# Graph edge messages with LayerNorm, summed per node, then residual LayerNorm

A Trainium2 kernel in Tile, and a series of changes to it. Each change is traced through the code, then its result is given.

The kernel takes the edge tiles in `PIECES` pieces, forms the edge rows on TensorE, and scatters them by indirect DMA into one DRAM buffer `sorted_d[s]` per split, grouped by pairs of source blocks. `places` counts the edges of each block in `room[s]` and gives every edge a row; `clear` fills the rows of a pair that may stay empty. `Pairs` items load a pair's rows, add the block's features by one-hot products, normalise and clip them, and sum them through the single PSUM slot of `pa` into `acc`; the list `FLOW` fixes at which step each item does what. The last split is handled by `Unit`, which also ends the residual LayerNorm and stores the output. Tile derives the semaphores from the accesses, manual dependences tie scatters to products, and counts that do not fit are collected in `bad`.

## The inputs

The reference program's inputs, by name, type and shape:

~~~text
x: float32 [6250, 128]
src: int32 [100000]
dst: int32 [100000]
edge_attr_128: float32 [100000, 128]
L0_gnn_W: float32 [384, 128]
L0_gnn_b: float32 [128]
L0_gnn_gamma: float32 [128]
L0_gnn_beta: float32 [128]
~~~

## The kernel

This version passes the check below. Parts that the changes do not touch are left out, as marked.

~~~python
from contextlib import ExitStack
import concourse.bass as bass
import concourse.tile as tile
from concourse import mybir
from concourse._compat import with_exitstack
from concourse.masks import make_identity
F32 = mybir.dt.float32
BF16 = mybir.dt.bfloat16
F16 = mybir.dt.float16
I32 = mybir.dt.int32
AF = mybir.ActivationFunctionType
ALU = mybir.AluOpType
AX = mybir.AxisListType
P = 128
D = 128
LN_EPS = 1e-5
N = 6250
E = 100000
TILES = 782
LAST = E - (TILES - 1) * P
NB, BN = 50, 125
RUN = 8
NPAD = 6400
PT = 4
WN = 42
TABLES = [(0, 512), (0, 1536), (0, NPAD)]
PIECES = 196
TABLE_FROM = [0, 13, 45, PIECES]
HALF = PIECES // 2
BANKS = {"hp": 2, "sel": 3, "tr": 1}
SPLITS = [(172, 4, 320, [4, 8, 12, 24, 44, 40, 40]),
          (172, 4, 320, [44, 44, 44, 40]),
          (127, 3, 192, [43, 42, 42]),
          (82, 2, 128, [42, 40]),
          (82, 2, 128, [42, 40]),
          (37, 1, 48, [37]),
          (37, 1, 48, [37]),
          (37, 1, 48, [37]),
          (36, 1, 48, [36])]
EARLY = 22
FIRST_PIECES = 4
TMAX = 44
BY_PE = 6
DIRECT = 3
FIRST = 48
FN = 4
PG = 7
PG_AT = 192
XG = 4
ROW = 132
ACW = 130
MAGIC = 12582912.0
BIG = 1.0e4
TINY = 1.0e-12
def first_tiles():
    out = [0]
    for n, _, _, _ in SPLITS:
        out.append(out[-1] + n)
    assert out[-1] == TILES
    return out
def dram_ap(t, offset, ap):
    return bass.AP(tensor=t.tensor, offset=t.offset + offset, ap=ap)
def col_bc(t, n):
    return t.unsqueeze(2).to_broadcast([t.shape[0], t.shape[1], n])
def row_bc(t, n):
    return t.unsqueeze(1).to_broadcast([t.shape[0], n, t.shape[1]])
def flat(t):
    return t.rearrange("p t d -> p (t d)")
def fast_path(ctx, tc, io, bad_d, found):
    nc = tc.nc
    first_tile = first_tiles()
    const = ctx.enter_context(tc.tile_pool(name="const", bufs=1))
    dram = ctx.enter_context(tc.tile_pool(name="dram", bufs=1, space=bass.MemoryType.DRAM))
    psum = ctx.enter_context(tc.tile_pool(name="psum", bufs=1, space=bass.MemoryType.PSUM))
    xb_d = [dram.tile([3, hi - lo, D], BF16, name=f"xb_d{k}") for k, (lo, hi) in enumerate(TABLES)]
    written = mybir.DependencyInfo(mybir.DependencyClass.Sync, mybir.DependencyReason.DATA)
    done = []
    def pe(i, cost=1):
        done.append((i.ins, cost))
        return i
    drel_d = dram.tile([PIECES, PT * P], BF16, name="drel_d")
    sorted_d = [dram.tile([NB * k * P + n * P, ROW], F32, name=f"sorted{s}")
                for s, (n, k, _, _) in enumerate(SPLITS)]
    tabs = ctx.enter_context(tc.tile_pool(name="tabs", bufs=1))
    place_pool = ctx.enter_context(tc.tile_pool(name="place", bufs=1))
    edge = ctx.enter_context(tc.tile_pool(name="edge", bufs=2))
    early = ExitStack()
    setup = early.enter_context(tc.tile_pool(name="setup", bufs=1))
    proj_pool = early.enter_context(tc.tile_pool(name="proj", bufs=2))
    xT_of = {}
    def load_x(g, k):
        xT = proj_pool.tile([P, XG * P], F32, name="xT", bufs=3)
        n = min(XG * P, (NPAD, TABLES[1][1])[k] - g * XG * P)
        nc.sync.dma_start(xT[:, :n], io[("xT", "xN")[k]][:, g * XG * P:g * XG * P + n])
        xT_of[g, k] = xT
    n0 = FIRST
    b_bc = const.tile([P, D], F32, name="b_bc")
    gamma_bc = const.tile([P, D], F32, name="gamma_bc")
    beta_bc = const.tile([P, D], F32, name="beta_bc")
    w3 = const.tile([P, 3, D], F32, name="w3")
    w_in = io["W"].rearrange("(k p) d -> p k d", p=P)
    src_i = setup.tile([P, TILES], I32, name="src_i")
    dst_i = setup.tile([HALF, 2, PT * P], I32, name="dst_i")
    base_i = setup.tile([1, PIECES], I32, name="base_i")
    dst0_i = setup.tile([1, BY_PE, PT * P], I32, name="dst0_i")
    DG = 2
    held = {}
    def edge_feats(q):
        t0 = q * PT
        g = min(DG, PIECES - q)
        eT = edge.tile([P, DG * PT * P], F32, name="eT", bufs=3)
# ... lines 112 to 115 left out
    eps = const.tile([P, 1], F32, name="eps")
# ... lines 117 to 120 left out
    gamma_r = const.tile([1, D], F32, name="gamma_r")
    x0 = setup.tile([P, P], F32, name="x0")
# ... lines 123 to 125 left out
    nc.sync.dma_start(x0, io["x0"])
    def first_dst(queue, h0, h1):
        queue.dma_start(dst0_i[:, h0:h1, :],
                        dram_ap(io["dstC"], h0 * PT * P,
                                [[BY_PE * PT * P, 1], [PT * P, h1 - h0], [1, PT * P]]))
    first_dst(nc.scalar, 0, DIRECT)
    warm = const.tile([P, 1], F32, name="warm")
# ... lines 133 to 142 left out
    def late_loads(*rows):
        for v, t in rows:
            nc.scalar.dma_start(t, dram_ap(io[v], 0, [[0, P], [1, D]]))
    iota_i = const.tile([P, P], I32, name="iota_i")
    nc.gpsimd.iota(iota_i, pattern=[[1, P]], base=0, channel_multiplier=0)
    part_i = const.tile([P, 1], I32, name="part_i")
    nc.gpsimd.iota(part_i, pattern=[[1, 1]], base=0, channel_multiplier=1)
    ident = const.tile([P, P], F32, name="ident")
    make_identity(nc, ident)
    spare_i = setup.tile([P, TMAX], I32, name="spare_i")
    nc.gpsimd.iota(spare_i, pattern=[[P, TMAX]], base=0, channel_multiplier=1)
    ones_h = const.tile([P, P], BF16, name="ones_h")
    nc.vector.memset(ones_h, 1.0)
    iota_row = const.tile([P, P], F32, name="iota_row")
    beside_t = psum.tile([P, 512], F32, name="beside")
    beside, counts = beside_t[:, :PG_AT], beside_t[:, PG_AT:]
    iota_p, zero_p, at = beside[:, 0:P], beside[:, P:P + 1], beside[:, P + 8:P + 8 + NB]
    part = const.tile([P, 1], F32, name="part")
    before = const.tile([P, P], BF16, name="before")
    ident_h = const.tile([P, P], BF16, name="ident_h")
    ident_f16 = const.tile([P, P], F16, name="ident_f16")
    twice_f16 = const.tile([P, P], F16, name="twice_f16")
    minus_f16 = const.tile([P, P], F16, name="minus_f16")
    minus_h = const.tile([P, P], BF16, name="minus_h")
    spare = const.tile([P, TMAX], F32, name="spare")
    part_w = const.tile([P, 1], F32, name="part_w")
    over_w = const.tile([P, 2], F32, name="over_w")
# ... lines 170 to 186 left out
    def late_constants():
        for r in rooms[1:]:
            nc.vector.memset(r, -1.0)
        nc.vector.tensor_scalar(minus_f16, ident, -1.0, None, op0=ALU.mult)
        nc.vector.tensor_scalar(twice_f16, ident, 2.0, None, op0=ALU.mult)
    empty = const.tile([P, RUN, ROW], F32, name="empty")
    none = const.tile([P, 2], F32, name="none")
    nc.vector.memset(none[:, 0:1], 0.0)
    nc.vector.memset(none[:, 1:2], 200.0)
    def clean():
        nc.scalar.copy(flat(empty), none[:, 0:1].to_broadcast([P, RUN * ROW]))
        nc.scalar.copy(empty[:, :, D], none[:, 1:2].to_broadcast([P, RUN]))
    def clear(s, p0, n, queue):
        _, k, f, _ = SPLITS[s]
        parts = 2 * (k * P - f) // RUN
        return queue.dma_start(
            dram_ap(sorted_d[s], 2 * (p0 * k * P + f) * ROW,
                    [[RUN * ROW, parts], [2 * k * P * ROW, n], [1, RUN * ROW]]),
            row_bc(flat(empty[:parts, :, :]), n))
    sgn = const.tile([P, D], F32, name="sgn")
    wsum = const.tile([P, 4], F32, name="wsum")
    wmean = const.tile([P, 4], F32, name="wmean")
    w = const.tile([P, 3, D], F32, name="w")
    bias = const.tile([P, D], F32, name="bias")
    sgn_r = const.tile([1, D], BF16, name="sgn_r")
    minus_one = const.tile([P, 1], F32, name="minus_one")
    nc.vector.memset(minus_one, -1.0)
    def signs():
        nc.vector.tensor_scalar(sgn_r, gamma_r, 0.0, 2.0, op0=ALU.is_ge, op1=ALU.mult)
        spread = psum.tile([P, 512], F32, name="pa")[:, :D]
        nc.tensor.matmul(spread, ones_h[0:1, :], sgn_r, start=True, stop=True)
        nc.scalar.activation(sgn, spread, AF.Identity, bias=minus_one)
    def weights(j0, j1):
        nc.vector.tensor_reduce(wsum[:, j0:j1], w3[:, j0:j1, :], axis=AX.X, op=ALU.add)
# ... lines 221 to 224 left out
    def weight_means(j):
        junk = setup.tile([P, D], F32, name=f"junk{j}")
        nc.scalar.activation(junk, w3[:, j, :], AF.Identity, scale=1.0 / D,
                             accum_out=wmean[:, j:j + 1])
    def weights_less(j):
        nc.gpsimd.tensor_tensor(w[:, j, :], w3[:, j, :], wmean[:, j:j + 1].to_broadcast([P, D]),
                                op=ALU.subtract)
        nc.gpsimd.tensor_tensor(w[:, j, :], w[:, j, :], sgn, op=ALU.mult)
    xb0 = setup.tile([P, 3, D], BF16, name="xb0")
    def first_rows():
        ps = psum.tile([P, XG, P], F32, name="tr", bufs=BANKS["tr"])[:, 0, :]
# ... lines 236 to 244 left out
    def biases():
        nc.vector.tensor_reduce(wsum[:, 3:4], b_bc.unsqueeze(1), axis=AX.X, op=ALU.add)
        nc.vector.tensor_scalar(wmean[:, 3:4], wsum[:, 3:4], 1.0 / D, None, op0=ALU.mult)
        nc.vector.scalar_tensor_tensor(bias, b_bc, wmean[:, 3:4], sgn, op0=ALU.subtract,
                                       op1=ALU.mult)
    bkt = const.tile([P, TILES], F32, name="bkt")
    bkt_h = const.tile([P, TILES], BF16, name="bkt_h")
    sloc = const.tile([P, TILES], F32, name="sloc")
    src_f = setup.tile([P, TILES], F32, name="src_f")
# ... lines 254 to 270 left out
    def source_places(t0, t1, c):
# ... lines 272 to 274 left out
        for s, (_, k, _, _) in enumerate(SPLITS):
            u0, u1 = max(t0, first_tile[s]), min(t1, first_tile[s + 1])
# ... lines 277 to 280 left out
        if t1 == TILES:
            for p0 in range(LAST, P, 32):
                nc.vector.memset(bkt_h[p0:p0 + 32, TILES - 1:TILES], 99.0)
    bad = const.tile([P, 8], F32, name="bad")
    nc.vector.memset(bad, 0.0)
    ones_f = const.tile([P, 1], F32, name="ones_f")
    nc.vector.memset(ones_f, 1.0)
    drel = setup.tile([HALF, 2, PT * P], BF16, name="drel")
    minus0 = setup.tile([HALF, 2], F32, name="minus0")
    drel0 = setup.tile([1, BY_PE, PT * P], BF16, name="drel0")
    minus00 = setup.tile([1, BY_PE], F32, name="minus00")
    def first_windows(h0, h1):
        for h in range(h0, h1):
# ... lines 294 to 298 left out
            nc.scalar.activation(drel0[:, h, :], dst0_i[:, h, :], AF.Identity,
                                 bias=minus00[:, h:h + 1])
    def windows():
        nc.scalar.mul(minus0, dst_i[:, :, 0], -1.0)
        for h in range(2):
            nc.scalar.activation(drel[:, h, :], dst_i[:, h, :], AF.Identity,
                                 bias=minus0[:, h:h + 1])
        nc.scalar.dma_start(drel_d.rearrange("(p h) e -> p (h e)", h=2), flat(drel))
    def check_windows():
        ends = setup.tile([HALF, 2, 2], F32, name="ends")
# ... lines 309 to 322 left out
    base_f = setup.tile([1, PIECES], F32, name="base_f")
    base_t = setup.tile([1, PIECES], F32, name="base_t")
    base_c = const.tile([1, PIECES], I32, name="base_c")
# ... lines 326 to 335 left out
    def check_bases():
        nc.vector.tensor_tensor(base_t, base_t, base_f, op=ALU.not_equal)
        nc.vector.tensor_reduce(bad[0:1, 3:4], base_t.unsqueeze(1), axis=AX.X, op=ALU.add)
    xa = tabs.tile([P, NB, 3 * D], BF16, name="xa")
    acc = tabs.tile([P, NB, ACW], F32, name="acc")
    n_proj = [-(-NB // XG), TABLES[1][1] // (XG * P)]
    n_banks = 0
    def store_part(xb_t, i):
        nc.sync.dma_start(dram_ap(xb_d[0], i * TABLES[0][1] * D, [[XG * D, P], [1, XG * D]]),
                          flat(xb_t[:, i]))
    def project(g, k):
# ... lines 347 to 352 left out
        ps = psum.tile([P, XG, P], F32, name=name, bufs=BANKS[name])
# ... lines 354 to 362 left out
        else:
            xb_t = proj_pool.tile([P, 3, XG, D], BF16, name="xb", bufs=4)
# ... lines 365 to 394 left out
    rooms = [const.tile([P, NB], F32, name=f"room{s}") for s in range(4)]
    room = [rooms[s % 4] for s in range(len(SPLITS))]
    place_i = const.tile([P, TILES], I32, name="place_i")
    nc.vector.memset(room[0], -1.0)
    def places(s, t0, T):
        cap = SPLITS[s][1] * P
        oh = place_pool.tile([P, NB, TMAX], BF16, name="oh")
        sc = place_pool.tile([P, NB, TMAX], F16, name="sc")
        far = place_pool.tile([P, NB, TMAX], F16, name="far")
# ... lines 404 to 419 left out
        end = place_pool.tile([P, NB + 1], F32, name="end")
        nc.vector.memset(end[:, 0:1], 0.0)
        nc.vector.tensor_copy(end[:, 1:], sc_v[:, :, T - 1])
        cnt = place_pool.tile([P, NB], BF16, name="cnt")
# ... lines 424 to 441 left out
        pos_t = place_pool.tile([P, TMAX], F32, name="pos")
# ... lines 443 to 447 left out
        else:
# ... lines 449 to 464 left out
            yield
            nc.vector.tensor_reduce(pos, sums[:, :PG * T].rearrange("p (g t) -> p t g", g=PG),
                                    axis=AX.X, op=ALU.add)
        place = place_pool.tile([P, TMAX], F32, name="place")
# ... lines 469 to 475 left out
        other = place_pool.tile([P, TMAX], F32, name="other")
# ... lines 477 to 482 left out
        if t0 == 0:
            nc.vector.tensor_tensor(room[s], room[s], ps[:, NB:2 * NB], op=ALU.add)
        yield
    def check_early():
        n = place_pool.tile([P, NB], F32, name="n_edges")
        nc.vector.tensor_scalar(n, room[0], SPLITS[0][2] - 0.5, None, op0=ALU.is_gt)
        nc.vector.tensor_reduce(bad[:, 4:5], n.unsqueeze(1), axis=AX.X, op=ALU.max)
    def check_room(s):
        for s, r in [(s, room[s])]:
            _, k, f, _ = SPLITS[s]
            n = place_pool.tile([P, NB], F32, name="n_edges")
            nc.vector.tensor_scalar(n, r, 1.0, None, op0=ALU.add)
            lo = place_pool.tile([P, NB], F32, name="lo")
            nc.vector.tensor_scalar(lo, n, float(f), None, op0=ALU.is_lt)
            nc.vector.scalar_tensor_tensor(lo, n, float(k * P), lo, op0=ALU.is_gt, op1=ALU.add)
            red = place_pool.tile([P, 1], F32, name="red")
            nc.vector.tensor_reduce(red, lo.unsqueeze(1), axis=AX.X, op=ALU.max)
            nc.vector.tensor_tensor(bad[:, 2:3], bad[:, 2:3], red, op=ALU.add)
            if s + 4 < len(SPLITS):
                nc.vector.memset(r, -1.0)
    def flags():
        found.append(nc.values_load(
            bad_d[0:1, 0:1], min_val=0, max_val=1 << 20,
            skip_runtime_bounds_check_because="a sum of small counts"))
    def all_checks():
        nc.tensor.matmul(counts[0:1, 0:8], ones_f, bad, start=True, stop=True)
        bad_n = const.tile([1, 1], F32, name="bad_n")
        nc.vector.tensor_reduce(bad_n, counts[0:1, 0:8].unsqueeze(1), axis=AX.X, op=ALU.add)
        nc.vector.tensor_copy(bad_d, bad_n)
    HS, HG = 9, 3
    hs_of = [const.tile([P, HG * PT, ROW], F32, name=f"hs{i}") for i in range(HS // HG)]
    for h in hs_of:
        nc.gpsimd.memset(h[:, :, D:ROW], 0.0)
    hs_all = [h[:, i * PT:(i + 1) * PT, :] for h in hs_of for i in range(HG)]
    def fill(q, n):
        r, t0 = q % HS, q * PT
        m = min(n * PT, TILES - t0)
        j = r % HG * PT
        nc.scalar.copy(hs_of[r // HG][:, j:j + m, D], sloc[:, t0:t0 + m])
    def edge_loads(q):
        if q % DG or q >= PIECES:
            return
        t0 = q * PT
        g = min(DG, PIECES - q)
        if ("eT", q // DG) not in held:
            edge_feats(q)
        db = edge.tile([P, DG * PT * P], BF16, name="db", bufs=3)
        if q >= BY_PE:
            c1 = g * PT * P
            nc.sync.dma_start(
                db[:, :c1], dram_ap(drel_d, t0 * P, [[0, P], [1, c1]]))
        held[q // DG] = (held.pop(("eT", q // DG)), db)
    def edge_window(q):
# ... lines 536 to 541 left out
        win = edge.tile([P, D], BF16, name="win", bufs=6)
# ... lines 543 to 545 left out
    def hot_row(q):
        db = psum.tile([P, PT * P], F32, name="sel", bufs=BANKS["sel"])
        nc.tensor.matmul(db, ones_h[0:1, :], drel0[0:1, q, :], start=True, stop=True)
        held["spread", q] = db
    def row_copy(q):
        row = setup.tile([P, PT * P], BF16, name="row", bufs=3)
        nc.scalar.copy(row, held.pop(("spread", q)))
        held["row", q] = row
    def edge_hot(q):
# ... lines 555 to 561 left out
        oh = edge.tile([P, PT * P], BF16, name="ohd", bufs=3)
# ... lines 563 to 565 left out
    def edges(s, q):
        for _ in edge_parts(q):
            pass
    def edge_parts(q):
# ... lines 570 to 573 left out
        hp = psum.tile([P, PT, P], F32, name="hp", bufs=2)
# ... lines 575 to 592 left out
    def split_of(t):
        return sum(t >= x for x in first_tile[1:])
# ... lines 595 to 603 left out
    TIE = (12, 195)
    waiting = []
    def scatters(n, tied):
# ... lines 607 to 612 left out
        for k, (s, q, j) in enumerate(waiting[:n]):
# ... lines 614 to 620 left out
            if "ready" in held:
                tc.add_manual_dep(i.ins, held.pop("ready").ins.name, written, reason="rows are out")
            if tied:
                tc.add_manual_dep(i.ins, at[k].name, written, reason="rows behind products")
# ... lines 625 to 631 left out
    def open_late():
        early.close()
        late["blk"] = ctx.enter_context(tc.tile_pool(name="blk", bufs=2))
        late["fin"] = ctx.enter_context(tc.tile_pool(name="fin", bufs=2))
        late["turn"] = 0
        late["msg"] = [late["blk"].tile([P, KMAX, ACW], F32, name=f"msg{i}", bufs=1)
# ... lines 638 to 640 left out
        for _ in range(BANKS["sel"]):
            sel = psum.tile([P, PT, P], F32, name="sel", bufs=BANKS["sel"])
            nc.tensor.matmul(flat(sel), ones_h, row_bc(ones_h, PT), start=True, stop=True)
    KMAX = 2 * max(k for _, k, _, _ in SPLITS)
    MS = 2
    cut = const.tile([P, D], F32, name="cut")
    g2 = const.tile([P, D], F32, name="g2")
    beta2 = const.tile([P, D], F32, name="beta2")
    rg = const.tile([P, D], F32, name="rg")
    part_of = const.tile([P, 1], F32, name="part_of")
# ... lines 651 to 662 left out
    AB = 4
    n_xs = -(-NB // AB)
    def acc_load(i):
        b0, m = i * AB, min(AB, NB - i * AB)
        nc.sync.dma_start(acc[:, b0:b0 + m, 0:D],
                          io["xblk"][:, b0 * D:(b0 + m) * D].rearrange("p (b d) -> p b d", d=D))
    def acc_scale(i0, i1):
        if i0 == 0:
            nc.vector.memset(acc[:, :, D:ACW], 0.0)
            late["rg"] = psum.tile([P, PT, P], F32, name="sel", bufs=BANKS["sel"])[:, 0, :]
# ... lines 673 to 678 left out
    def load_pairs(s, p, n):
        k = 2 * SPLITS[s][1]
        rows = late["blk"].tile([P, KMAX, ROW], F32, name="hl", bufs=4)
        for i in range(n):
            nc.sync.dma_start(flat(rows[:, i * k:(i + 1) * k, :]),
                              dram_ap(sorted_d[s], (p + i) * k * P * ROW,
                                      [[k * ROW, P], [1, k * ROW]]))
        loaded[s, p] = rows
    class Pairs:
# ... lines 688 to 694 left out
        def block(self, j):
            return 2 * (self.p + j // self.kp) + j % 2
        def ones(self):
            blk, k = late["blk"], self.k
            self.hl = loaded.pop((self.s, self.p))
            self.ohe = blk.tile([P, KMAX, P], F32, name="ohe", bufs=4)
            nc.vector.tensor_tensor(self.ohe[:, :k, :],
                                    self.hl[:, :k, D:D + 1].to_broadcast([P, k, P]),
                                    row_bc(iota_p, k), op=ALU.is_equal)
        def turn(self):
            self.ohn = late["blk"].tile([P, KMAX, P], BF16, name="ohn", bufs=2)
            half = self.ohe.bitcast(BF16)
            for j0, m in [(0, self.k)]:
                tr = psum.tile([P, PT, P], F32, name="tr", bufs=BANKS["tr"]).bitcast(BF16)
                tr = tr.rearrange("p t (h d) -> p (t h) d", h=2)
                for j in range(m):
                    pe(nc.tensor.transpose(tr[:, j, :], half[:, j0 + j, 1::2], ident_h))
                self.tr = tr
        def turned(self):
            nc.scalar.copy(self.ohn[:, :self.k, :], self.tr[:, :self.k, :])
        def seed(self, g):
            j0, m = self.groups[g]
            self.sel[g] = psum.tile([P, PT, P], F32, name="sel", bufs=BANKS["sel"])
            nc.scalar.copy(self.sel[g][:, :m, :], self.hl[:, j0:j0 + m, 0:D])
        def pick(self, g):
            j0, m = self.groups[g]
            if g in self.sel:
                sel = self.sel[g]
            else:
                name = "hp" if (g + self.p * len(self.groups)) % 2 else "sel"
                sel = psum.tile([P, PT, P], F32, name=name, bufs=BANKS[name])
                nc.tensor.matmul(sel[:, :m, :], ident, self.hl[:, j0:j0 + m, 0:D], start=True,
                                 stop=False, skip_group_check=True)
                self.sel[g] = sel
            for j in range(m):
                b = self.block(j0 + j)
                for i in range(3):
                    pe(nc.tensor.matmul(sel[:, j, :], self.ohn[:, j0 + j, :],
                                        xa[:, b, i * D:(i + 1) * D], start=False,
                                        stop=j == m - 1 and i == 2, skip_group_check=True))
        def square(self, g):
            blk, m = late["blk"], self.groups[g][1]
            ss = blk.tile([P, PT], F32, name="ss", bufs=4)
            sq = blk.tile([P, PT, P], F32, name="sq")
            for j in range(m):
                nc.scalar.activation(sq[:, j, :], self.sel[g][:, j, :], AF.Square,
                                     accum_out=ss[:, j:j + 1])
            std = blk.tile([P, PT], F32, name="std", bufs=4)
            nc.scalar.activation(std[:, :m], ss[:, :m], AF.Sqrt, bias=eps, scale=1.0 / D)
            self.std[g] = std
        def root(self, g):
            m = self.groups[g][1]
            self.rstd[g] = late["blk"].tile([P, PT], F32, name="rstd", bufs=4)
            nc.vector.reciprocal(self.rstd[g][:, :m], self.std[g][:, :m])
        def scale(self, g):
            j0, m = self.groups[g]
            rstd = self.rstd[g]
            for j in range(m):
                nc.vector.scalar_tensor_tensor(self.msg[:, j0 + j, 0:D], self.sel[g][:, j, :],
                                               rstd[:, j:j + 1], cut, op0=ALU.mult, op1=ALU.max)
        def sums(self, i=0, halves=(0, 1)):
            k = self.kp
            if 0 in halves:
                pa_t = psum.tile([P, 512], F32, name="pa")
                self.pa = pa_t[:, :2 * ACW].rearrange("p (h d) -> p h d", h=2)
            for h in halves:
                for j in range(h, k, 2):
                    pe(nc.tensor.matmul(self.pa[:, h, :], self.ohe[:, i * k + j, :],
                                        self.msg[:, i * k + j, :],
                                        start=(j == h), stop=(j == k - 2 + h)), 4)
        def add(self, i=0):
            b = 2 * (self.p + i)
            nc.vector.tensor_tensor(acc[:, b:b + 2, :], acc[:, b:b + 2, :], self.pa,
                                    op=ALU.add)
    beta_p = counts[:, 0:D]
    def beta_row():
        nc.vector.tensor_copy(beta_p, beta_bc)
    class Unit:
        def __init__(self, p0, n):
            self.p0, self.n, self.s = p0, n, len(SPLITS) - 1
            self.kp = 2 * SPLITS[self.s][1]
            self.k, self.b0, self.m = n * self.kp, 2 * p0, 2 * n
            self.sel = {}
        def load(self):
            self.hl = late["blk"].tile([P, KMAX, ROW], F32, name="hl", bufs=4)
# ... lines 780 to 784 left out
        def ones(self):
            k = self.k
            self.ohe = late["blk"].tile([P, KMAX, P], F32, name="ohe", bufs=4)
            nc.vector.tensor_tensor(self.ohe[:, :k, :],
                                    self.hl[:, :k, D:D + 1].to_broadcast([P, k, P]),
                                    row_bc(iota_p, k), op=ALU.is_equal)
        def turn(self):
            self.ohn = late["blk"].tile([P, KMAX, P], BF16, name="ohn", bufs=2)
            half = self.ohe.bitcast(BF16)
            tr = psum.tile([P, PT, P], F32, name="tr", bufs=BANKS["tr"]).bitcast(BF16)
            self.tr = tr.rearrange("p t (h d) -> p (t h) d", h=2)
            for j in range(self.k):
                nc.tensor.transpose(self.tr[:, j, :], half[:, j, 1::2], ident_h)
        def turned(self, engine=None):
            copy = engine.tensor_copy if engine else nc.scalar.copy
            copy(self.ohn[:, :self.k, :], self.tr[:, :self.k, :])
        def seed(self, g, engine):
            j0, m = g * self.kp, self.kp
            name = "hp" if (self.p0 + g) % 4 == 3 else "sel"
            sel = psum.tile([P, PT, P], F32, name=name, bufs=BANKS[name])
            if engine is nc.scalar:
                nc.scalar.copy(sel[:, :m, :], self.hl[:, j0:j0 + m, 0:D])
            else:
                nc.tensor.matmul(sel[:, :m, :], ident, self.hl[:, j0:j0 + m, 0:D], start=True,
                                 stop=False, skip_group_check=True)
            self.sel[g] = sel
        def pick(self, g, engine=None):
            j0, m = g * self.kp, self.kp
            if g not in self.sel:
                self.seed(g, engine)
            sel = self.sel[g]
            for j in range(m):
                b = 2 * (self.p0 + g) + j % 2
                for i in range(3):
                    nc.tensor.matmul(sel[:, j, :], self.ohn[:, j0 + j, :],
                                     xa[:, b, i * D:(i + 1) * D], start=False,
                                     stop=j == m - 1 and i == 2, skip_group_check=True)
        def square(self):
            blk = late["blk"]
            ss = blk.tile([P, KMAX + FN], F32, name="ss8", bufs=3)
            for g in range(self.n):
                sq = blk.tile([P, PT, P], F32, name="sq")
                for j in range(self.kp):
                    jj = g * self.kp + j
                    nc.scalar.activation(sq[:, j, :], self.sel[g][:, j, :], AF.Square,
                                         accum_out=ss[:, jj:jj + 1])
            self.ss = ss
        def deviations(self, older=None):
            self.older, ss = older, self.ss
            if older:
                fsq = late["blk"].tile([P, PT, P], F32, name="sq")
                for j in range(older.m):
                    nc.scalar.activation(fsq[:, j, :], older.y[:, j, :], AF.Square,
                                         accum_out=ss[:, self.k + j:self.k + j + 1])
            self.std = late["blk"].tile([P, KMAX + FN], F32, name="std8", bufs=3)
            c = self.k + (self.older.m if self.older else 0)
            nc.scalar.activation(self.std[:, :c], ss[:, :c], AF.Sqrt, bias=eps, scale=1.0 / D)
        def center(self):
            m = self.m
            less = late["fin"].tile([P, FN], F32, name="less", bufs=2)
            nc.gpsimd.tensor_tensor(less[:, :m], self.total[:, :m],
                                    part_of.to_broadcast([P, m]), op=ALU.mult)
            nc.gpsimd.tensor_tensor(self.y, self.y, col_bc(less[:, :m], D), op=ALU.add)
        def finish(self):
            nc.gpsimd.tensor_tensor(self.y, self.y, col_bc(self.frstd, D), op=ALU.mult)
            self.store()
        def root(self):
            self.rstd = late["blk"].tile([P, KMAX + FN], F32, name="rstd8", bufs=3)
            c = self.k + (self.older.m if self.older else 0)
            nc.vector.reciprocal(self.rstd[:, :c], self.std[:, :c])
            if self.older:
                self.older.frstd = self.rstd[:, self.k:c]
            self.msg = late["msg"][late["turn"] % MS]
            late["turn"] += 1
        def scale(self, g):
            for j in range(self.kp):
                jj = g * self.kp + j
                nc.vector.scalar_tensor_tensor(self.msg[:, jj, 0:D], self.sel[g][:, j, :],
                                               self.rstd[:, jj:jj + 1], cut, op0=ALU.mult,
                                               op1=ALU.max)
        def sums(self, g):
            if (self.p0 + g) % 2 or not self.p0:
                pa_t = psum.tile([P, PT, P], F32, name="hp", bufs=BANKS["hp"])
                pa = flat(pa_t)
            else:
                pa = psum.tile([P, 512], F32, name="pa")
            pa = pa[:, :2 * ACW].rearrange("p (h d) -> p h d", h=2)
            for h in range(2):
                for j in range(h, self.kp, 2):
                    jj = g * self.kp + j
                    nc.tensor.matmul(pa[:, h, :], self.ohe[:, jj, :], self.msg[:, jj, :],
                                     start=(j == h), stop=(j == self.kp - 2 + h))
            self.pa = {**getattr(self, "pa", {}), g: pa}
        def add(self, g):
            b = self.b0 + 2 * g
            nc.vector.tensor_tensor(acc[:, b:b + 2, :], acc[:, b:b + 2, :], self.pa[g],
                                    op=ALU.add)
        def begin(self, engine):
            b0, m = self.b0, self.m
            y = late["fin"].tile([P, FN, D], F32, name="y", bufs=5)
            self.y = y[:, :m, :]
            engine.tensor_tensor(self.y, acc[:, b0:b0 + m, 0:D], row_bc(g2, m), op=ALU.mult)
        def stats(self, total=None):
            if total is None:
                total = late["fin"].tile([P, FN], F32, name="total", bufs=4)
# ... lines 890 to 895 left out
        def plain_var(self):
            ss = late["fin"].tile([P, FN], F32, name="var", bufs=2)
            fsq = late["blk"].tile([P, PT, P], F32, name="sq")
# ... lines 899 to 901 left out
            self.fstd = late["fin"].tile([P, FN], F32, name="fstd", bufs=2)
            nc.scalar.activation(self.fstd[:, :self.m], ss[:, :self.m], AF.Sqrt, bias=eps,
                                 scale=1.0 / D)
        def plain_norm(self):
            frstd = late["fin"].tile([P, FN], F32, name="frstd", bufs=2)
            nc.vector.reciprocal(frstd[:, :self.m], self.fstd[:, :self.m])
            self.frstd = frstd[:, :self.m]
        def var(self, shared=None):
            fin = late["fin"]
            fsq = late["blk"].tile([P, PT, P], F32, name="sq")
            var = fin.tile([P, FN], F32, name="var", bufs=2) if shared is None else shared
# ... lines 913 to 917 left out
            self.fstd = fin.tile([P, FN], F32, name="fstd", bufs=2)
            nc.scalar.activation(self.fstd[:, :self.m], var[:, :self.m], AF.Sqrt, bias=eps,
                                 scale=1.0 / D ** 3)
        def norm(self):
            fin, m = late["fin"], self.m
            self.frstd = fin.tile([P, FN], F32, name="frstd", bufs=2)
            nc.vector.reciprocal(self.frstd[:, :m], self.fstd[:, :m])
            self.shift = fin.tile([P, FN], F32, name="shift", bufs=1)
            nc.vector.scalar_tensor_tensor(self.shift[:, :m], self.total[:, :m], -1.0 / D,
                                           self.frstd[:, :m], op0=ALU.mult, op1=ALU.mult)
        def end(self, last=None, j0=0, j1=0):
# ... lines 929 to 934 left out
            else:
                for j in range(j0, j1):
                    nc.vector.tensor_scalar(y[:, j, :], y[:, j, :], self.frstd[:, j:j + 1],
                                            self.shift[:, j:j + 1], op0=ALU.mult, op1=ALU.add)
        def store(self, queue=nc.sync):
            queue.dma_start(io["out"][:, self.b0 * D:(self.b0 + self.m) * D], flat(self.y))
    n_split = len(SPLITS)
    def run(g, n=1):
        for _ in range(n):
            next(g, None)
# ... lines 945 to 956 left out
    def warm_up(n):
        for _ in range(n):
            ps = psum.tile([P, PT, P], F32, name="hp", bufs=2)
            nc.tensor.matmul(flat(ps), ones_h, row_bc(ones_h, PT), start=True, stop=True)
# ... lines 961 to 992 left out
    ready = const.tile([P, 1], F32, name="ready")
# ... lines 994 to 1058 left out
    for n, (want, g, T, s) in enumerate(pieces):
# ... lines 1060 to 1073 left out
        for x in at_slots:
            steps_at.setdefault(x, []).append(g)
        if n + 1 == len(pieces) or pieces[n + 1][3] != s:
            others[at_slots[-1] + 1] = lambda s=s: check_room(s)
    others[at_slots[-1] + 3] = all_checks
    others[at_slots[-1] + 4] = beta_row
    others[at_slots[-1] + 5] = flags
    TWINS = 10
    pairs, first_item = [], []
    for s in range(n_split - 1):
        n = 0 if SPLITS[s][1] > 2 else TWINS if s == n_split - 2 else NB // 4
        first_item.append(len(pairs))
        pairs += [(s, p, 2) for p in range(0, 2 * n, 2)]
        pairs += [(s, p, 1) for p in range(2 * n, NB // 2)]
    first_item.append(len(pairs))
    at_work = {}
    n_steps = 0
    def second(step):
        return lambda x: step(x) if len(x.groups) > 1 else None
    def single(step):
        return lambda x: step(x) if len(x.groups) == 1 else None
    def double(step):
        return single(lambda x: step(x) if x.n > 1 else None)
    def lone(step):
        return second(lambda x: step(x) if x.n == 1 else None)
    def twin(step):
        return second(lambda x: step(x) if x.n > 1 else None)
    FLOW = [(15, twin(lambda x: x.add(1))), (14, twin(lambda x: x.add(0))),
            (14, lone(lambda x: x.add())), (11, second(lambda x: (x.root(1), x.scale(1)))),
            (14, double(lambda x: x.add(1))), (12, double(lambda x: x.add(0))),
            (13, single(lambda x: x.add() if x.n == 1 else None)),
            (9, lambda x: (x.root(0), x.scale(0))), (13, lone(lambda x: x.sums())),
            (13, twin(lambda x: x.sums(0))), (14, twin(lambda x: x.sums(1))),
            (8, second(lambda x: x.pick(1))), (6, second(lambda x: x.pick(0))),
            (5, single(lambda x: x.pick(0))),
            (7, second(lambda x: x.seed(1))), (5, second(lambda x: x.seed(0))),
            (3, single(lambda x: (x.turned(), x.seed(0)))),
            (9, second(lambda x: x.square(1))), (7, lambda x: x.square(0)),
            (4, second(lambda x: x.turned())), (2, lambda x: x.turn()),
            (10, single(lambda x: None if x.behind else x.sums())),
            (11, single(lambda x: x.sums() if x.behind else None)),
            (12, double(lambda x: x.sums(1))),
            (0, lambda x: x.ones()),
            (-6, None)]
    def work(n):
        nonlocal n_steps
        for _ in range(n):
            for off, step in FLOW:
                i = n_steps - LEAD - off
                if i % 4 or not 0 <= i // 4 < len(pairs):
                    continue
                if step is None:
                    load_pairs(*pairs[i // 4])
                    continue
                if off == 0:
                    x = at_work[i // 4] = Pairs(i // 4, *pairs[i // 4])
                    x.behind = i >= 4 and len(at_work[i // 4 - 1].groups) > 1
                step(at_work[i // 4])
            n_steps += 1
    LEAD, ENDQ, ENDS = 6, 1, 0
    LAG = 5
    PACE = [(first_tile[1] // PT + LAG, 6.0), (180, 7.0)]
    due_at, done_rows = {}, 0.0
    rows_of = [n * 2 * SPLITS[s][1] for s, _, n in pairs]
    def rows_to_steps(rows):
        for i, n in enumerate(rows_of):
            if rows < n:
                return 4 * i + int(4 * rows / n)
            rows -= n
        return 4 * len(rows_of)
    for q in range(-(-TILES // PT) + 1):
        due_at[q] = rows_to_steps(done_rows)
# ... lines 1146 to 1149 left out
    def steps_due(q):
        return due_at[min(q, -(-TILES // PT))]
    cleared = {s: 0 for s in range(n_split)}
    def clear_pairs(s, n):
        for p0 in range(cleared[s], min(cleared[s] + n, NB // 2)):
            i = clear(s, p0, 1, nc.sync)
            if s == 0:
                tc.declare_no_dep(i.ins, group="early", reason="see check_early")
                tc.add_to_no_dep_group("clear", i.ins)
            cleared[s] = p0 + 1
    CLEAR_AT = (16, 42)
    def clear_ahead(q):
        q0, q1 = CLEAR_AT
        want = q + 1 - q0 if q < q1 else q1 - q0 + (q + 1 - q1) * 5 // 4
        for s in range(1, n_split):
            clear_pairs(s, min(NB // 2, max(0, want - (s - 1) * (NB // 2))) - cleared[s])
    ahead = DIRECT + 2
    for q in range(PIECES):
# ... lines 1168 to 1187 left out
        if not TIE[0] <= q < TIE[1]:
            scatters(len(waiting), False)
        for g in steps_at.pop(q, []):
            run(g)
# ... lines 1192 to 1195 left out
        if TIE[0] < q < TIE[1]:
            scatters(len(waiting) - PT, True)
        if s == 0:
            if todo and q >= DIRECT and q % 4 != 3:
# ... lines 1200 to 1215 left out
    def at(i):
        return 0 <= i < n
# ... lines 1218 to 1321 left out
    totals, variances, fstds, frstds, shifts = [
        fin.tile([P, 2 * c.m], F32, name=f"last_{v}", bufs=1) for v in "tvdrs"]
# ... lines 1324 to 1346 left out
def gnn_resnorm_kernel(ctx, tc, io):
    nc = tc.nc
    keep = ctx.enter_context(tc.tile_pool(name="keep", bufs=1))
    bad_t = keep.tile([1, 1], I32, name="bad_t")
# ... lines 1351 to 1356 left out
G_CHUNK = 16
G_GROUP = 4
G_NODES = 8
def general_path(ctx, tc, io):
# ... lines 1361 to 1364 left out
    const = ctx.enter_context(tc.tile_pool(name="g_const", bufs=1))
    dram = ctx.enter_context(tc.tile_pool(name="g_dram", bufs=1, space=bass.MemoryType.DRAM))
    psum = ctx.enter_context(tc.tile_pool(name="g_psum", bufs=2, space=bass.MemoryType.PSUM))
    xa_d = dram.tile([N, D], F32, name="g_xa_d")
    xb_d = dram.tile([N, D], F32, name="g_xb_d")
    tables = [dram.tile([n_rows, D], F32, name=f"g_acc{k}") for k in range(G_GROUP)]
    groups = [(b0, min(G_NODES, NB - b0)) for b0 in range(0, NB, G_NODES)]
    def by_block(t, b0, n):
        return dram_ap(t, b0 * D, [[NB * D, BN], [D, n], [1, D]])
    x_sb = const.tile([P, NB, D], F32, name="g_x_sb")
    nc.scalar.dma_start(flat(x_sb), io["xblk"])
    ident = const.tile([P, P], F32, name="g_ident")
    make_identity(nc, ident)
    wn = const.tile([P, 2, D], F32, name="g_wn")
    nc.scalar.dma_start(wn, io["W"][0:2 * D, :].rearrange("(k p) d -> p k d", p=P))
    we = const.tile([P, D], F32, name="g_we")
    nc.scalar.dma_start(we, io["W"][2 * D:3 * D, :])
    b_bc = const.tile([P, D], F32, name="g_b_bc")
    gamma_bc = const.tile([P, D], F32, name="g_gamma_bc")
    beta_bc = const.tile([P, D], F32, name="g_beta_bc")
    for t, v in ((b_bc, io["b"]), (gamma_bc, io["gamma"]), (beta_bc, io["beta"])):
        nc.scalar.dma_start(t, dram_ap(v, 0, [[0, P], [1, D]]))
    eps = const.tile([P, 1], F32, name="g_eps")
    nc.vector.memset(eps, LN_EPS)
    kmm = const.tile([P, P], I32, name="g_kmm")
    nc.gpsimd.iota(kmm, pattern=[[-1, P]], base=0, channel_multiplier=1)
    before = const.tile([P, P], F32, name="g_before")
    nc.vector.tensor_scalar(before, kmm, 0.0, None, op0=ALU.is_ge)
    spare_i = const.tile([P, 1], I32, name="g_spare_i")
    nc.gpsimd.iota(spare_i, pattern=[[1, 1]], base=N, channel_multiplier=1)
    spare = const.tile([P, 1], F32, name="g_spare")
    nc.vector.tensor_copy(spare, spare_i)
    with tc.tile_pool(name="g_node", bufs=2) as node:
        zero = node.tile([P, zrows * D], F32, name="g_zero", bufs=1)
# ... lines 1399 to 1401 left out
        for b0, n in groups:
            xa = node.tile([P, G_NODES, D], F32, name="g_xa")
            xb = node.tile([P, G_NODES, D], F32, name="g_xb")
            for j in range(n):
                pt = psum.tile([P, G_GROUP, D], F32, name="g_pt")
                nc.tensor.transpose(pt[:, 0, :BN], x_sb[:BN, b0 + j, :], ident[:BN, :BN])
                xT = node.tile([P, D], F32, name="g_xT")
                nc.scalar.copy(xT[:, :BN], pt[:, 0, :BN])
                ph = psum.tile([P, G_GROUP, D], F32, name="g_ph")
# ... lines 1411 to 1422 left out
    def rows_ap(t, row0, parts, per_part, row):
        return dram_ap(t, row0 * row, [[per_part * row, parts], [1, per_part * row]])
    with tc.tile_pool(name="g_load", bufs=2) as load, tc.tile_pool(name="g_work", bufs=2) as work:
        for e0, parts, n in chunks:
            et = load.tile([P, G_CHUNK, D], F32, name="g_et")
            nc.scalar.dma_start(flat(et[:parts, :n, :]), rows_ap(ea, e0, parts, n, D))
            si = load.tile([P, G_CHUNK], I32, name="g_si")
            nc.scalar.dma_start(si[:parts, :n], rows_ap(src, e0, parts, n, 1))
            di = load.tile([P, G_CHUNK], I32, name="g_di")
            nc.scalar.dma_start(di[:parts, :n], rows_ap(dst, e0, parts, n, 1))
            srow = load.tile([P, P * G_CHUNK], I32, name="g_srow")
# ... lines 1434 to 1436 left out
            sf = load.tile([P, G_CHUNK], F32, name="g_sf")
            nc.vector.tensor_copy(sf[:parts, :n], si[:parts, :n])
            soff = load.tile([P, G_CHUNK], F32, name="g_soff")
            nc.vector.tensor_scalar(soff[:parts, :n], sf[:parts, :n], spare[:parts], None,
                                    op0=ALU.subtract)
            for j0 in range(0, n, G_GROUP):
                m = min(G_GROUP, n - j0)
                ga = work.tile([P, G_GROUP, D], F32, name="g_ga")
                gb = work.tile([P, G_GROUP, D], F32, name="g_gb")
# ... lines 1446 to 1452 left out
                same = work.tile([P, G_GROUP, P], F32, name="g_same")
                count = work.tile([P, G_GROUP], F32, name="g_count")
# ... lines 1455 to 1460 left out
                first = work.tile([P, G_GROUP], F32, name="g_first")
# ... lines 1462 to 1465 left out
                idx = work.tile([P, G_GROUP], I32, name="g_idx")
                nc.vector.tensor_scalar(idx[:parts, :m], first[:parts, :m], spare[:parts], None,
                                        op0=ALU.add)
                pt = psum.tile([P, G_GROUP, D], F32, name="g_pt")
# ... lines 1470 to 1472 left out
                eT = work.tile([P, G_GROUP, P], F32, name="g_eT")
                nc.scalar.copy(eT[:, :m, :parts], pt[:, :m, :parts])
                ph = psum.tile([P, G_GROUP, D], F32, name="g_ph")
# ... lines 1476 to 1482 left out
                st = work.tile([P, G_GROUP, 6], F32, name="g_st")
                mv = work.tile([P, G_GROUP, 2], F32, name="g_mv")
# ... lines 1485 to 1487 left out
                std = work.tile([P, G_GROUP], F32, name="g_std")
                nc.scalar.activation(std[:parts, :m], mv[:parts, :m, 1], AF.Sqrt, bias=eps[:parts])
                rstd = work.tile([P, G_GROUP], F32, name="g_rstd")
                nc.vector.reciprocal(rstd[:parts, :m], std[:parts, :m])
                z = work.tile([P, G_GROUP, D], F32, name="g_z")
# ... lines 1493 to 1501 left out
                msg = work.tile([P, G_GROUP, D], F32, name="g_msg")
                nc.scalar.activation(msg[:parts, :m, :], z[:parts, :m, :], AF.Relu)
                pm = psum.tile([P, G_GROUP, D], F32, name="g_pm")
# ... lines 1505 to 1507 left out
                sums = work.tile([P, G_GROUP, D], F32, name="g_sums")
# ... lines 1509 to 1515 left out
    with tc.tile_pool(name="g_fin", bufs=2) as fin:
        for b0, n in groups:
            accs = []
            for k, t in enumerate(tables):
                a = fin.tile([P, G_NODES, D], F32, name=f"g_a{k}")
# ... lines 1521 to 1525 left out
            st = fin.tile([P, G_NODES, 6], F32, name="g_fst")
            mv = fin.tile([P, G_NODES, 2], F32, name="g_fmv")
# ... lines 1528 to 1530 left out
            std = fin.tile([P, G_NODES], F32, name="g_fstd")
            nc.scalar.activation(std[:BN, :n], mv[:BN, :n, 1], AF.Sqrt, bias=eps[:BN])
            rstd = fin.tile([P, G_NODES], F32, name="g_frstd")
            nc.vector.reciprocal(rstd[:BN, :n], std[:BN, :n])
            y = fin.tile([P, G_NODES, D], F32, name="g_y")
# ... lines 1536 to 1539 left out
def kernel(**inputs):
# ... lines 1541 to 1566 left out
    io = {k[3:]: nc.dram_tensor(k, v.shape, mybir.dt.from_np(v.dtype), kind="ExternalInput").ap()
          for k, v in arrays.items()}
    io["out"] = nc.dram_tensor("out", (P, NB * D), F32, kind="ExternalOutput").ap()
# ... lines 1570 to 1574 left out
~~~

## The check

Each version is built for the chip and then run in the instruction-level simulator with its race detector on. The run must end, and the outputs must be finite and agree with the reference within bounds. A version can fail by a data race (a PSUM bank conflict among them), a semaphore race, a deadlock, NaN or inf, wrong values, a read of memory that it has not written, or a refusal by the build. The simulator fills memory that was never written with NaN and refuses most reads of bytes that still belong to an earlier tile. Tile gives a tile its slot at its first write; tiles of one tag take their slots in the order in which the code first writes them, while other ready work may be reordered; a deadlock over slots is found when the kernel is built.

## Change 1, to the kernel above

~~~diff
--- before.py
+++ after.py
@@ -835,10 +835,13 @@
                 fsq = late["blk"].tile([P, PT, P], F32, name="sq")
                 for j in range(older.m):
                     nc.scalar.activation(fsq[:, j, :], older.y[:, j, :], AF.Square,
-                                         accum_out=ss[:, self.k + j:self.k + j + 1])
+                                         accum_out=ss[:, KMAX + j:KMAX + j + 1])
             self.std = late["blk"].tile([P, KMAX + FN], F32, name="std8", bufs=3)
-            c = self.k + (self.older.m if self.older else 0)
-            nc.scalar.activation(self.std[:, :c], ss[:, :c], AF.Sqrt, bias=eps, scale=1.0 / D)
+            c = KMAX + (self.older.m if self.older else 0)
+            for c0, c1 in [(0, c)] if self.k == KMAX else [(0, self.k), (KMAX, c)]:
+                if c0 < c1:
+                    nc.scalar.activation(self.std[:, c0:c1], ss[:, c0:c1], AF.Sqrt, bias=eps,
+                                         scale=1.0 / D)
         def center(self):
             m = self.m
             less = late["fin"].tile([P, FN], F32, name="less", bufs=2)
~~~

The change moves the squares of the older unit in `ss` to columns from `KMAX` on, and `deviations` takes the square root over two column ranges where `self.k` is below `KMAX`. Two things are to be checked: whether the columns of `self.std` that `root` reads and hands on as `older.frstd` are those `deviations` wrote, and whether each range given to `AF.Sqrt` covers only written columns of `ss`.

`KMAX` is `2 * max(k for _, k, _, _ in SPLITS)`, which is 8. A `Unit` works on split 8 with `k` 1, so `self.kp` is 2 and `self.k` equals `self.m`; `y[:, :m, :]` of a tile `FN` wide keeps both at 4 or less. `deviations` therefore takes the two-range branch: with an older unit it writes columns 0 to `self.k` - 1 and 8 to 7 + `older.m` of a fresh `std8` tile. `root` is unchanged. Its `c` is still `self.k + (self.older.m if self.older else 0)`, and it runs `nc.vector.reciprocal(self.rstd[:, :c], self.std[:, :c])`. With both numbers 4 this reads columns 0 to 7, and columns 4 to 7 were never written.

The `blk` pool is opened after `early.close()`, so those bytes can still belong to a tile of the closed pools, and the read is refused. On a chip `older.frstd` would hold reciprocals of stale bytes.

In `ss`, `square` fills columns 0 to `self.k` - 1 and the loop over `older` fills 8 onward, within 12 columns. Each `AF.Sqrt` range covers only those. The fault is the read in `root`.

Verdict: it reads memory that it has not written, or goes out of bounds.

Result: the version read memory that it had not written, or went out of bounds.

~~~text
RuntimeError: Attempt to read data for sbuf tensor std8_18255 (id: 2335) accessed memory that's potentially conflicting with
  - xb_2431 (line 364, id: 302)
~~~

## Change 2, to the kernel above

~~~diff
--- before.py
+++ after.py
@@ -498,8 +498,6 @@
             red = place_pool.tile([P, 1], F32, name="red")
             nc.vector.tensor_reduce(red, lo.unsqueeze(1), axis=AX.X, op=ALU.max)
             nc.vector.tensor_tensor(bad[:, 2:3], bad[:, 2:3], red, op=ALU.add)
-            if s + 4 < len(SPLITS):
-                nc.vector.memset(r, -1.0)
     def flags():
         found.append(nc.values_load(
             bad_d[0:1, 0:1], min_val=0, max_val=1 << 20,
~~~

The change removes from `check_room` the memset that set the split's room tile to -1 when a split four places later exists. Two things are to be checked: whether `room[s + 4]` holds -1 in every block when `places` first uses it for split `s + 4`, and whether the count that `check_room` takes from `r` for those splits covers that split's edges alone.

`room = [rooms[s % 4] for s in range(len(SPLITS))]`, so splits 0, 4 and 8 count in one tile. That tile is set to -1 by `nc.vector.memset(room[0], -1.0)`, and `late_constants` sets only `rooms[1:]`. The removed memset was the one that followed split 0. Split 0 has 172 * 128 = 22016 edges, so the tile holds 439 on average when `places` starts on split 4. There `cap` is 2 * 128 = 256, and the first edge of a block is already counted as number 440. No edge of split 4 is given one of positions 0 to 127 of its block; the `n * P` further rows of `sorted_d` leave room for edges past `cap`.

`clear` for split 4 has `f` 128: it writes 32 * 8 = 256 rows of each pair, from row 256 on, and leaves rows 0 to 255 to the edges. `load_pairs` reads all 512 rows of the pair, of which 256 were never written. They are NaN in `sorted_d[4]`.

The count in `check_room` is wrong as well: it sums splits 0 and 4, about 650 against 256, and raises `bad`. `flags` only appends that value to `found`, and no printed line of `fast_path` holds `load_pairs` back for it, so the NaN rows are read.

Verdict: it produces NaN or inf.

Result: the version produced NaN or inf.

~~~text
NonfiniteError: sorted4_75 has 33792 nan elements, 50%
~~~

## Change 3, to the kernel above

~~~diff
--- before.py
+++ after.py
@@ -1098,21 +1098,22 @@
         return second(lambda x: step(x) if x.n == 1 else None)
     def twin(step):
         return second(lambda x: step(x) if x.n > 1 else None)
-    FLOW = [(15, twin(lambda x: x.add(1))), (14, twin(lambda x: x.add(0))),
-            (14, lone(lambda x: x.add())), (11, second(lambda x: (x.root(1), x.scale(1)))),
-            (14, double(lambda x: x.add(1))), (12, double(lambda x: x.add(0))),
-            (13, single(lambda x: x.add() if x.n == 1 else None)),
-            (9, lambda x: (x.root(0), x.scale(0))), (13, lone(lambda x: x.sums())),
-            (13, twin(lambda x: x.sums(0))), (14, twin(lambda x: x.sums(1))),
+    FLOW = [(14, twin(lambda x: x.add(1))), (12, twin(lambda x: x.add(0))),
+            (14, lone(lambda x: x.add())),
+            (11, second(lambda x: (x.root(1), x.scale(1)))),
+            (13, single(lambda x: x.add())),
+            (9, second(lambda x: (x.root(0), x.scale(0)))),
+            (9, single(lambda x: (x.root(0), x.scale(0)))),
+            (13, lone(lambda x: x.sums())),
             (8, second(lambda x: x.pick(1))), (6, second(lambda x: x.pick(0))),
             (5, single(lambda x: x.pick(0))),
             (7, second(lambda x: x.seed(1))), (5, second(lambda x: x.seed(0))),
             (3, single(lambda x: (x.turned(), x.seed(0)))),
-            (9, second(lambda x: x.square(1))), (7, lambda x: x.square(0)),
+            (9, second(lambda x: x.square(1))), (7, second(lambda x: x.square(0))),
+            (7, single(lambda x: x.square(0))),
             (4, second(lambda x: x.turned())), (2, lambda x: x.turn()),
-            (10, single(lambda x: None if x.behind else x.sums())),
-            (11, single(lambda x: x.sums() if x.behind else None)),
-            (12, double(lambda x: x.sums(1))),
+            (11, twin(lambda x: x.sums(0))), (13, twin(lambda x: x.sums(1))),
+            (10, single(lambda x: x.sums())),
             (0, lambda x: x.ones()),
             (-6, None)]
     def work(n):
~~~

The change rewrites `FLOW`: twins run `sums` and `add` at earlier offsets, the `double` entries go, and single-group items share one `sums` and one `add` entry. Two things are to be checked: whether both pairs of a single-group item with `n` above 1 still reach `acc`, and whether each twin's `sums` follows the `scale` of its rows and leaves `pa` unread by no earlier `add`.

Splits 5, 6 and 7 have `k` 1, so `kp` is 2. `pairs` gives the first two of them `NB // 4` = 12 items each with `n` 2, and split 7 gets `TWINS` = 10. Such an item has 4 columns, which one `PT`-wide group holds, so it goes through the `single` entries. Those are now `(10, single(lambda x: x.sums()))` and `(13, single(lambda x: x.add()))`, both with the default `i=0`. `sums` multiplies columns 0 and 1 only, and `add` updates `acc` at block `2 * self.p`. Nothing calls `sums(1)` or `add(1)` for these items. Columns 2 and 3 of `ohe` and `msg`, the pair `p + 1`, never reach `acc`.

So 34 pairs lose their edges of one split, about 95 per block each time. Odd pairs up to 19 lose three splits, about 284 of a block's 2000 edges. All bytes are written and finite, and the output is wrong.

The twins are in order: `scale(0)` at 9, `sums(0)` at 11, `add(0)` at 12, `scale(1)` at 11, `sums(1)` at 13, `add(1)` at 14. A following single's `sums` comes in that last step, but `add(1)` stands first in `FLOW`.

Verdict: it gives wrong values.

Result: the version gave wrong values.

~~~text
output 0 (6250, 128): relative error 1.051e-01 (under 2e-2 is asked for); farthest at (4952, 53): 1.0891309976577759 for 3.433257818222046
~~~

## Change 4, to the kernel above

~~~diff
--- before.py
+++ after.py
@@ -28,15 +28,13 @@
 TABLE_FROM = [0, 13, 45, PIECES]
 HALF = PIECES // 2
 BANKS = {"hp": 2, "sel": 3, "tr": 1}
-SPLITS = [(172, 4, 320, [4, 8, 12, 24, 44, 40, 40]),
-          (172, 4, 320, [44, 44, 44, 40]),
-          (127, 3, 192, [43, 42, 42]),
-          (82, 2, 128, [42, 40]),
-          (82, 2, 128, [42, 40]),
-          (37, 1, 48, [37]),
-          (37, 1, 48, [37]),
-          (37, 1, 48, [37]),
-          (36, 1, 48, [36])]
+SPLITS = [(168, 4, 320, [4, 8, 12, 24, 44, 44, 32]),
+          (124, 3, 192, [42, 42, 40]),
+          (124, 3, 192, [42, 42, 40]),
+          (124, 3, 192, [42, 42, 40]),
+          (80, 2, 128, [40, 40]),
+          (80, 2, 128, [40, 40]),
+          (82, 2, 128, [42, 40])]
 EARLY = 22
 FIRST_PIECES = 4
 TMAX = 44
~~~

The change replaces the nine entries of `SPLITS` by seven, so that the last split, which `Unit` handles, has a `k` of 2. Two things are to be checked: whether a `Unit` with `kp` of 4 stays within `KMAX` columns, the `tr` bank and the `ss8` tile in every step, and whether each block's edge count in every new split lies between `f` and `k * P`.

Split 0 keeps `k` 4, so `KMAX` stays 8. With `k` 2 the `Unit` has `kp` 4, and `m` = `2 * n` must fit `FN` = 4, so `n` is at most 2 and `self.k` at most 8. `hl`, `ohe`, `ohn` and `msg` have `KMAX` columns. `tr` is one bank, 4 * 128 fp32, seen as 8 * 128 bf16, which takes 8 transposes. `seed`, `pick` and `sq` use `kp` = 4 columns of a `PT` = 4 tile. `ss8`, `std8` and `rstd8` have 12 columns, and `self.k + older.m` is at most 8 + 4. Every step fits.

The tiles sum to 782. Average edges per block are 430, 317, 205 and, with 10400 edges, 208 in the last split. The caps are 512, 384, 256 and 256, the `f` values 320, 192, 128 and 128. The kernel above puts 172, 127 and 82 tiles under the same `k` and `f`, so on average no cap is nearer than before, and the narrowest distance to `f` is 77, over five times √205. Rooms 0 to 2 are reused by splits 4 to 6, and `check_room` resets them because `s + 4` is below 7.

Verdict: it passes the check.

Result: the version passed the check.
